# A change to a kernel

A Trainium2 kernel in raw Bass. Each change is traced through the code before it is run; then its result is given, and at the end why.

## The inputs

From the reference program:

~~~python
kernel_name = 'mk_gnn_resnorm_d2_gnn_r64_2c0baa'
~~~

The reference program's inputs, by name, type and shape:

~~~text
x: float32 [50000, 128]
src: int32 [12500]
dst: int32 [12500]
edge_attr_128: float32 [12500, 128]
L0_gnn_W_self0: float32 [128, 128]
L0_gnn_W_neigh0: float32 [128, 128]
L0_gnn_b0: float32 [128]
L0_gnn_W_self1: float32 [128, 128]
L0_gnn_W_neigh1: float32 [128, 128]
L0_gnn_b1: float32 [128]
L1_gnn_Wq: float32 [128, 512]
L1_gnn_bq: float32 [512]
L1_gnn_Wk: float32 [128, 512]
L1_gnn_bk: float32 [512]
L1_gnn_Wv: float32 [128, 512]
L1_gnn_bv: float32 [512]
L1_gnn_We: float32 [128, 512]
L1_gnn_be: float32 [512]
L1_gnn_Wskip: float32 [128, 512]
L1_gnn_bskip: float32 [512]
L1_gnn_ln_g: float32 [512]
L1_gnn_ln_b: float32 [512]
L1_gnn_Wlin: float32 [512, 128]
L1_gnn_blin: float32 [128]
~~~

## The kernel

This version passes the check below. Parts that the changes do not touch are left out, as marked.

~~~python
from contextlib import ExitStack
import concourse.bass as bass
from concourse import mybir
P = 128
F32 = mybir.dt.float32
BF16 = mybir.dt.bfloat16
I32 = mybir.dt.int32
U16 = mybir.dt.uint16
NOWHERE = 65535
ALU = mybir.AluOpType
ACT = mybir.ActivationFunctionType
AX = mybir.AxisListType
CREDIT = 16
FAR = 1000000
BIG = 1e30
EPS = 1e-5
ACT_SET = "natural_log_exp_and_others"
def gnn_kernel(nc, x, src, dst, edge_attr, Ws0, Wn0, b0, Ws1, Wn1, b1, Wq, bq, Wk, bk, Wv, bv, We, be,
               Wskip, bskip, ln_g, ln_b, Wlin, blin, out):
    N, D = x.shape
    E = src.shape[0]
    HC = Wq.shape[1]
    H = HC // D
    SCALE = float(D) ** -0.5
    R = 4
    BLK = R * P
    NBLK = -(-N // BLK)
    NT = -(-E // P)
    TAIL = E - (NT - 1) * P
    TILES = 104
    assert TILES >= NT + 3 and TILES >= NBLK + 3 and D == P and H == 4
    SUP = TILES // R
    RED = -(-N // P)
    SLOTS = (SUP - 1) * BLK
    GT, LAG, XT, XD = 7, 10, 12, 20
    x1_tab = nc.dram_tensor("x1_tab", [N + SLOTS, D], F32).ap()
    h1e_tab = nc.dram_tensor("h1e_tab", [SLOTS, D], F32).ap()
    cut_m = nc.dram_tensor("cut_m", [NT * H, 4], F32).ap()
    unused = nc.dram_tensor("unused", [17 * BLK, D], F32).ap()
    redirect = nc.dram_tensor("redirect", [RED * P, 1], I32).ap()
    with ExitStack() as ctx:
        def sb(name, shape, dt=F32):
            return ctx.enter_context(nc.sbuf_tensor(name, shape, dt))
        def bank(name):
            return ctx.enter_context(nc.psum_tensor(name, [P, 512], F32))
        def sem(name):
            return ctx.enter_context(nc.semaphore(name))
        ident = sb("ident", [P, P])
        dst_row = sb("dst_row", [P, TILES * P], U16)
        Ws0_s, Wn0_s, Ws1_s, Wn1_s = (sb(n, [P, D]) for n in ("Ws0_s", "Wn0_s", "Ws1_s", "Wn1_s"))
        Wv_s, We_s, Wskip_s = (sb(n, [P, HC]) for n in ("Wv_s", "We_s", "Wskip_s"))
# ... lines 52 to 64 left out
        crow = sb("crow", [P, D])
# ... lines 66 to 68 left out
        SRC, DST, REP, EID = range(4)
# ... lines 70 to 80 left out
        ROWS = SLOTS // P
# ... lines 82 to 85 left out
        def carve(n):
            a = carve_at[0]
            carve_at[0] += n
            assert carve_at[0] <= 2 * ROWS * P
            return big[:, a:a + n]
# ... lines 91 to 127 left out
        b_nm3 = carve(4)
        b_small_end = carve_at[0]
        carve_at[0] = 0
        d_ea = [carve(D) for _ in range(4)]
        d_x1s = [carve(D) for _ in range(4)]
        d_x1d = [carve(D) for _ in range(XD)]
        d_xT = [carve(3 * D) for _ in range(XT)]
        d_same = [carve(P) for _ in range(2)]
        d_al, d_at = carve(H * NT), carve(H * NT)
        d_sel = carve(H * TILES)
        d_vex = carve(HC)
# ... lines 139 to 159 left out
        f_x1, f_x1c, f_z, f_z1, f_t, f_sum, f_out = (carve(D) for _ in range(7))
        def head_tail(t, at):
            return t.rearrange("p (h c) -> p h c", h=H)[:, :, at]
        d_end = carve_at[0]
        a_xs = [sb(f"a_xs{k}", [P, R, D]) for k in range(4)]
        a_same = [sb(f"a_same{k}", [P, R, P]) for k in range(2)]
        a_xsT, a_mnT, a_h1dT, a_xdT = (sb(n, [P, BLK]) for n in ("a_xsT", "a_mnT", "a_h1dT", "a_xdT"))
        a_rows = [sb(f"a_rows{k}", [P, R, D]) for k in range(2)]
        a_colT, a_colH = sb("a_colT", [P, P]), sb("a_colH", [P, P])
        a_colR = sb("a_colR", [P, 2 * P])
        a_st = sb("a_st", [P, 96])
        pb = [bank(f"pb{i}") for i in range(8)]
# ... lines 172 to 177 left out
        def step(name):
            if name not in steps:
                steps[name] = phase_scope[0].enter_context(nc.semaphore(name))
            return steps[name]
        def turn_end(it, ago=0):
            return it + (CREDIT + 1 - ago)
        def made(lags, name, it, lag):
            return turn_end(it, lag - lags[name])
        def freed(lags, name, it, lag, buffers):
            return turn_end(it, lag + buffers - lags[name])
        def landed(n):
            return n * 16 + 16
        def wait_apart(eng, s, value):
            eng.wait_ge(s, value)
            eng.sem_inc(s_passed, 1)
        def credit(eng, names):
            for n in names.split():
                eng.sem_inc(step(n), CREDIT)
# ... lines 196 to 203 left out
        dma_r = [sem(f"dma_r{k}") for k in range(2)]
        dma_c = [sem(f"dma_c{k}") for k in range(4)]
        dma_cr, dma_gc = ([sem(f"{n}{k}") for k in range(2)] for n in ("dma_cr", "dma_gc"))
        dma_ea, dma_xs, dma_xd, dma_co = ([sem(f"{n}{k}") for k in range(4)]
                                          for n in ("dma_ea", "dma_xs", "dma_xd", "dma_co"))
        dma_cs = [sem(f"dma_cs{k}") for k in range(8)]
        dma_f, dma_fx, dma_fo = sem("dma_f"), sem("dma_fx"), sem("dma_fo")
# ... lines 211 to 214 left out
        LOADS = []
# ... lines 216 to 219 left out
            def ld(o, i):
                LOADS.append(1)
                sp.dma_start(o, i).then_inc(s_ld, 16)
# ... lines 223 to 248 left out
        def gather_src(g, s):
            for r in range(min(R, NT - R * s)):
                g.indirect_dma_start(out=a_xs[s % 4][:, r, :], out_offset=None, in_=x,
                                     in_offset=bass.IndirectOffsetOnAxis(ap=idx[:, SRC, R * s + r:R * s + r + 1], axis=0),
                                     bounds_check=N - 1, oob_is_err=False).then_inc(dma_a[s % 4], 16)
# ... lines 254 to 284 left out
        NLOADS = 7 + 3 + 3 + 7 + 7 + 3 + 3
        vi = [0]
        pi = [0]
        def vdone(ins):
            vi[0] += 1
            ins.then_inc(s_sv, 1)
            return vi[0]
        def pdone(ins):
            pi[0] += 1
            ins.then_inc(s_sp, 1)
            return pi[0]
# ... lines 296 to 302 left out
            def w(n):
                pe.wait_ge(s_sv, vm[n])
# ... lines 305 to 332 left out
            def sum_heads(o, lhs, rhs):
                for h in range(H):
                    t = pe.matmul(o, lhs(h), rhs(h), start=(h == 0), stop=(h == H - 1))
                return t
# ... lines 337 to 354 left out
            def d(name, ins):
                ins.then_inc(s_sv, 1)
                count[0] += 1
                assert vm[name] == count[0], name
            def w(n):
                v.wait_ge(s_sv, vm[n])
            def p(n):
                v.wait_ge(s_sp, pm[n])
# ... lines 363 to 402 left out
            def less_mean(n, b, o, at, bias):
                p(n)
                v.tensor_reduce(col_s[:, at:at + 4], pb[b][:].rearrange("p (h d) -> p h d", h=H), AX.X, ALU.add)
                v.drain()
                v.scalar_tensor_tensor(out=col_s[:, at + 4:at + 8], in0=col_s[:, at:at + 4], scalar=1.0 / D,
                                       in1=vshare[:, bias:bias + 4], op0=ALU.mult, op1=ALU.subtract)
                v.drain()
                for h in range(H):
                    t = v.tensor_scalar(o[:, h, :], pb[b][:, h * P:(h + 1) * P], col_s[:, at + 4 + h:at + 5 + h], None,
                                        ALU.subtract)
                d(n, t)
# ... lines 414 to 488 left out
            d("crow", v.tensor_tensor(crow[:], pb[7][:, P:2 * P], set_b[:, D:2 * D], ALU.add))
# ... lines 490 to 497 left out
        PT, PH, PY, PMG = pb[0], pb[1], (pb[2], pb[3]), ((pb[4], pb[5]), (pb[6], pb[7]))
        last_base = N - BLK
        def base_of(j):
            return min(j * BLK, last_base)
        def rows_of(t, b):
            if isinstance(b, int):
                return t[b:b + BLK, :].rearrange("(p r) d -> p (r d)", r=R)
            return t[bass.ds(b, BLK), :].rearrange("(p r) d -> p (r d)", r=R)
        B_LAG = dict(b_pxT=0, b_xT=0, b_ph=0, b_h1=0, b_py=1, b_s1=1, b_bn1=1, b_x1=1, b_px1T=2, b_x1T=2, b_pmg=2,
                     b_x1c=2, b_vs=3, b_var=3, b_z=3, b_e=4, b_t=4, b_w=4, b_s2=5, b_bn2=5, b_nm3=5, b_o=6)
        AHEAD = 2
# ... lines 509 to 511 left out
            def ghost():
                ghosts[0] += 1
                return unused[(ghosts[0] - 1) * BLK:ghosts[0] * BLK, :].rearrange("(p r) d -> p (r d)", r=R)
            def turn(it, u, load, x1_at, out_at, before_x1=None, before_out=None):
                if load is not None:
                    sp.wait_ge(step("b_pxT"), freed(B_LAG, "b_pxT", it, -AHEAD, 4))
                    sp.dma_start(b_x[(u + AHEAD) % 4], load).then_inc(dma_ld[(u + AHEAD) % 4], 16)
                sp.wait_ge(step("b_o"), made(B_LAG, "b_o", it, out_lag))
                if before_out:
                    sp.wait_ge(before_out[0], landed(before_out[1]))
                sp.dma_start(out_at, b_o[u % 2]).then_inc(dma_st[u], 16)
                sp.wait_ge(step("b_x1"), made(B_LAG, "b_x1", it, x1_lag))
                if before_x1:
                    sp.wait_ge(before_x1[0], landed(before_x1[1]))
                sp.dma_start(x1_at, b_x1[(u - x1_lag) % 4]).then_inc(dma_st1[u], 16)
            def edge_turn(it):
                def place(t, j):
                    return rows_of(t, base_of(j)) if 0 <= j < NBLK else ghost()
                n = ((it - 1) % 4, (it - 1) // 4 + 1)
                turn(it, it % 4, rows_of(x, base_of(it + AHEAD)) if it + AHEAD < TILES else None,
                     place(x1_tab, it - x1_lag), place(out, it - out_lag),
                     (dma_st1[n[0]], n[1]) if it - x1_lag == NBLK - 1 else None,
                     (dma_st[n[0]], n[1]) if it - out_lag == NBLK - 1 else None)
# ... lines 535 to 582 left out
        def mv(t):
            return t.rearrange("p (r s) -> p r s", s=2)
# ... lines 585 to 676 left out
            def x1c(it, u):
                g.wait_ge(step("b_x1"), made(B_LAG, "b_x1", it, 2))
                g.wait_ge(step("b_z"), freed(B_LAG, "b_z", it, 2, 2))
                g.tensor_tensor(b_x1c[u % 2].rearrange("p (r d) -> p r d", r=R),
                                b_x1[(u - 2) % 4].rearrange("p (r d) -> p r d", r=R),
                                cl[:].rearrange("p (a d) -> p a d", a=1).to_broadcast([P, R, D]),
                                ALU.add).then_inc(step("b_x1c"), 1)
            def node_row(t):
                where = idx[:, DST, t:t + 1] if t < NT else tail_i[:, 0:1]
                g.indirect_dma_start(out=ypart[:, t, :], out_offset=None, in_=x,
                                     in_offset=bass.IndirectOffsetOnAxis(ap=where, axis=0),
                                     bounds_check=N - 1, oob_is_err=False).then_inc(dma_y[t % 4], 16)
            def redirect_rows(where, rows, k):
                g.indirect_dma_start(out=redirect, out_offset=bass.IndirectOffsetOnAxis(ap=where, axis=0), in_=rows,
                                     in_offset=None, bounds_check=N - 1, oob_is_err=False).then_inc(dma_p[k], 16)
# ... lines 692 to 728 left out
        NG = NT // R + 1
        LAST = NG - 1
        assert NT % R == 2 and NG * BLK <= SLOTS
        def after(eng, name, j):
            if not isinstance(j, int) or j >= 0:
                eng.wait_ge(step(name), j + 1)
        def after_apart(eng, name, j):
            if not isinstance(j, int) or j >= 0:
                wait_apart(eng, step(name), j + 1)
        def landed_before(eng, s, n):
            if not isinstance(n, int) or n > 0:
                eng.wait_ge(s, n * 16)
        def blocks(t):
            return t.rearrange("p (r d) -> p r d", r=R)
        def tile_of(t, r):
            return t[:, r * P:(r + 1) * P]
        def four_rows(row):
            return row.rearrange("p (a d) -> p a d", a=1).to_broadcast([P, R, D])
        def run_matrices(v, ph, s):
            after(v, ph + "_pmT", s - 2)
            for r in range(min(R, NT - R * s)):
                t = R * s + r
                m = v.tensor_scalar(a_same[s % 2][:, r, :], dst_row[:, t * P:(t + 1) * P], dst_f[:, t + 1:t + 2],
                                    rdeg[:, t:t + 1], ALU.is_equal, ALU.mult)
            m.then_inc(step(ph + "_mat"), 1)
        def edge_columns(v, ph, s, mT):
            n = min(R, NT - R * s)
            after(v, ph + "_mnT", s)
            v.tensor_copy(a_colT[:, R * s:R * s + n], blocks(mT)[:, 0:n, P - 1])
            v.tensor_copy(a_colH[:, R * s:R * s + n], blocks(mT)[:, 0:n, 0]).then_inc(step(ph + "_col"), 1)
        def split_means(pe, ph, o):
            after(pe, ph + "_col", LAST)
            pe.transpose(pb[1][:, 0:P], a_colT[:], ident[:])
            pe.transpose(pb[1][:, P:2 * P], a_colH[:], ident[:]).then_inc(step(ph + "_pcol"), 1)
            pe.wait_ge(step(ph + "_colR"), 1)
            pe.matmul(o, a_colR[:, 0:P], split_T[:, 1:P + 1], start=True, stop=False)
            pe.matmul(o, a_colR[:, P:2 * P], split_H[:, 1:P + 1], start=False, stop=True).then_inc(step(ph + "_pspl"), 1)
        def split_act(act, ph, o, mT):
            act.wait_ge(step(ph + "_pcol"), 1)
            act.activation(a_colR[:], pb[1][:, 0:2 * P], ACT.Copy).then_inc(step(ph + "_colR"), 1)
            act.wait_ge(step(ph + "_pspl"), 1)
            act.activation(tile_of(mT, NT % R), o, ACT.Copy).then_inc(step(ph + "_spl"), 1)
        def means(pe, s, o, rows):
            for r in range(min(R, NT - R * s)):
                t = pe.matmul(tile_of(o, r), rows(r), a_same[s % 2][:, r, :], start=True, stop=True)
            return t
        def a_pool(g):
            for s in range(4, NG):
                after(g, "a_pmT", s - 4)
                gather_src(g, s)
        def a_dve(v):
            run_matrices(v, "a", 0)
            for s in range(NG + 1):
# ... lines 782 to 785 left out
                if s >= 1:
                    yp = ypart[:, R * (s - 1):R * s, :]
                    after(v, "a_py", s - 1)
                    v.tensor_tensor(yp, blocks(pb[7][:]), yp, ALU.add).then_inc(step("a_yp"), 1)
                    after(v, "a_prow", s - 1)
                    landed_before(v, dma_r[(s - 1) % 2], (s - 1) // 2)
                    v.tensor_tensor(a_rows[(s - 1) % 2][:], blocks(pb[0][:]), four_rows(nb0[:]),
                                    ALU.add).then_inc(step("a_rows"), 1)
                if s < NG:
                    after(v, "a_ph1s", s)
                    v.tensor_tensor(h1s[:, R * s:R * s + R, :], blocks(pb[5][:]), four_rows(nb0[:]),
                                    ALU.max).then_inc(step("a_h1s"), 1)
        def a_act(act):
            for s in range(NG + 1):
# ... lines 800 to 803 left out
                if s < NG:
                    after(act, "a_pxs", s)
                    after(act, "a_ph1s", s - 1)
                    act.activation(a_xsT[:], pb[2][:], ACT.Copy).then_inc(step("a_xsT"), 1)
                    n = min(R, NT - R * s) * P
                    after(act, "a_pmT", s)
                    after(act, "a_ph1d", s - 1)
                    after(act, "a_col", s - 1)
                    act.activation(a_mnT[:, 0:n], pb[4][:, 0:n], ACT.Copy).then_inc(step("a_mnT"), 1)
                    after(act, "a_pxd", s)
                    act.activation(a_xdT[:], pb[3][:], ACT.Copy).then_inc(step("a_xdT"), 1)
                    if s == LAST:
                        split_act(act, "a", tile_of(pb[4], NT % R), a_mnT[:])
        def a_pe(pe):
            for k in range(4):
                pe.wait_ge(dma_y[k], 16 * len(range(k, NT + 1, 4)))
            for s in range(NG + 1):
                if s < NG:
                    pe.wait_ge(dma_a[s % 4], 16 * sum(min(R, NT - R * q) for q in range(s % 4, s + 1, 4)))
                    after(pe, "a_xsT", s - 1)
                    for r in range(R):
# ... lines 825 to 827 left out
                    after(pe, "a_mnT", s - 1)
                    means(pe, s, pb[4], lambda r: a_xs[s % 4][:, r, :]).then_inc(step("a_pmT"), 1)
                if s >= 1:
                    after(pe, "a_h1d", s - 1)
# ... lines 832 to 845 left out
                if s < NG:
# ... lines 847 to 857 left out
                    if s == LAST:
                        pe.wait_ge(step("a_spl"), 1)
                    pe.matmul(pb[6][:], Wn0_s[:], a_mnT[:], start=False, stop=True).then_inc(step("a_ph1d"), 1)
        def store_rows(sp, name, queues, tab, base):
            for s in range(NG):
                after(sp, name, s)
                sp.dma_start(tab[base + s * BLK:base + (s + 1) * BLK, :].rearrange("(r p) d -> p r d", p=P),
                             a_rows[s % 2][:]).then_inc(queues[s % 2], 16)
            for k in range(2):
                sp.wait_ge(queues[k], 16 * len(range(k, NG, 2)))
        def a_sync(sp):
            store_rows(sp, "a_rows", dma_r, h1e_tab, 0)
        def c_pool(g):
            for s in range(NG):
                landed_before(g, dma_c[s % 4], R * (s // 4))
                after(g, "c_pmT", s - 2)
                for r in range(min(R, NT - R * s)):
                    t = R * s + r
                    g.indirect_dma_start(out=h1s[:, t, :], out_offset=None, in_=h1e_tab,
                                         in_offset=bass.IndirectOffsetOnAxis(ap=hidx[:, t:t + 1], axis=0),
                                         bounds_check=SLOTS - 1, oob_is_err=False).then_inc(dma_c[s % 4], 16)
        c_mnT = (a_mnT, a_xsT)
        c_stat = (a_st[:, 0:24], a_st[:, 64:88])
        MT, YB = (pb[2], pb[3]), (pb[4], pb[5])
        def four(j):
            return ypart[:, R * j:R * j + R, :]
        def c_pe(pe):
            for s in range(NG + 1):
                if s < NG:
                    pe.wait_ge(dma_c[s % 4], 16 * sum(min(R, NT - R * q) for q in range(s % 4, s + 1, 4)))
                    after(pe, "c_mat", s)
                    after(pe, "c_mnT", s - 2)
                    means(pe, s, MT[s % 2], lambda r: h1s[:, R * s + r, :]).then_inc(step("c_pmT"), 1)
                    if s == LAST:
                        split_means(pe, "c", tile_of(MT[s % 2], NT % R))
                if s >= 1:
                    j = s - 1
                    after(pe, "c_y", j - 2)
                    after(pe, "c_mnT", j)
                    if j == LAST:
                        pe.wait_ge(step("c_spl"), 1)
                    for r in range(R):
                        t = pe.matmul(tile_of(YB[j % 2], r), tile_of(c_mnT[j % 2], r), Wn1_s[:], start=True, stop=True)
                    t.then_inc(step("c_py"), 1)
        def c_act(act):
            for s in range(NG + 2):
                if s < NG:
                    n = min(R, NT - R * s) * P
                    after(act, "c_pmT", s)
                    after(act, "c_py", s - 2)
                    after(act, "c_col", s - 2)
                    act.activation(c_mnT[s % 2][:, 0:n], MT[s % 2][:, 0:n], ACT.Copy).then_inc(step("c_mnT"), 1)
                if s == LAST:
                    split_act(act, "c", tile_of(MT[s % 2], NT % R), c_mnT[s % 2][:])
                if s >= 2:
                    j = s - 2
                    after(act, "c_bn", j)
                    act.activation(a_st[:, 32:36], mv(a_st[:, 24:32])[:, :, 1], ACT.Ln, bias=eps[:, 0:1]).then_inc(step("c_l"), 1)
                    after(act, "c_l", j)
                    after(act, "c_n0", j - 1)
                    act.activation(a_st[:, 36:40], a_st[:, 32:36], ACT.Exp, scale=-0.5).then_inc(step("c_r"), 1)
                    after(act, "c_nm", j)
                    landed_before(act, dma_cr[j % 2], j // 2)
                    for r in range(R):
                        t = act.activation(a_rows[j % 2][:, r, :], ypart[:, R * j + r, :], ACT.Identity,
                                           scale=a_st[:, 36 + r:37 + r], bias=a_st[:, 40 + r:41 + r])
                    t.then_inc(step("c_x1"), 1)
        def c_dve(v):
            run_matrices(v, "c", 0)
            for s in range(NG + 2):
                if s < NG:
                    if s + 1 < NG:
                        run_matrices(v, "c", s + 1)
                    v.tensor_tensor(four(s), four(s), four_rows(crow[:]), ALU.add).then_inc(step("c_yc"), 1)
                    edge_columns(v, "c", s, c_mnT[s % 2][:])
                if s >= 2:
                    j = s - 2
                    after(v, "c_r", j)
                    v.scalar_tensor_tensor(out=a_st[:, 44:48], in0=mv(a_st[:, 24:32])[:, :, 0], scalar=-1.0,
                                           in1=a_st[:, 36:40], op0=ALU.mult, op1=ALU.mult).then_inc(step("c_n0"), 1)
                    after(v, "c_n0", j)
                    after(v, "c_x1", j - 1)
                    v.tensor_scalar(a_st[:, 40:44], a_st[:, 44:48], 1.0, None, ALU.add).then_inc(step("c_nm"), 1)
                if 1 <= s <= NG:
                    j = s - 1
                    after(v, "c_py", j)
                    after(v, "c_yc", j)
                    v.tensor_tensor(four(j), blocks(YB[j % 2][:]), four(j), ALU.add).then_inc(step("c_y"), 1)
                    after(v, "c_y", j)
                    for r in range(R):
                        t = v.bn_stats(c_stat[j % 2][:, 6 * r:6 * r + 6], ypart[:, R * j + r, :])
                    t.then_inc(step("c_st"), 1)
                    after_apart(v, "c_st", j)
                    after_apart(v, "c_l", j - 1)
                    for r in range(R):
                        t = v.bn_aggr(a_st[:, 24 + 2 * r:26 + 2 * r], c_stat[j % 2][:, 6 * r:6 * r + 6])
                    t.then_inc(step("c_bn"), 1)
        def c_sync(sp):
            store_rows(sp, "c_x1", dma_cr, x1_tab, N)
        TB, OTB, PB, GB, VB, OB0, OB1, LB = pb
        OB = (OB0, OB1)
        LY = LB[:, 0:D]
        MEAN, VAR, RS = 0, 1, 2
        def hs(t, h):
            return t[:, h * D:(h + 1) * D]
        D_TURNS = NT + LAG + 3
        GROUPS = -(-NT // GT)
        def live(j):
            return 0 <= j < NT
        def ends_group(j):
            return live(j) and (j % GT == GT - 1 or j == NT - 1)
        def rows_in(g):
            return H * min(GT, NT - GT * g)
        def saves(k, c, step_, skip):
            return len([j for j in range(k, c + 1, step_) if j != skip]) if c >= k else 0
        def saved(eng, queues, n, c):
            if c >= 0:
                k = c % n
                eng.wait_ge(queues[k], 16 * (saves(k, c, n, NT - 1) + saves(k, c, n, 0)))
        def d_sync(sp):
            def load(j):
                n = TAIL if j == NT - 1 else P
                after(sp, "d_pT", j - 4)
                sp.dma_start(d_ea[j % 4][0:n, :], edge_attr[j * P:j * P + n, :]).then_inc(dma_ea[j % 4], 16)
            def save(c):
                after(sp, "d_on", c)
                if c < NT - 1:
                    sp.dma_start(f_T[c:c + 1, :], d_on[c % 4][P - 1:P, :]).then_inc(dma_co[c % 4], 16)
                    sp.dma_start(f_s[c:c + 1, 0:4], scr[c % 8][P - 1:P, :]).then_inc(dma_cs[c % 8], 16)
                if c > 0:
                    sp.dma_start(f_H[c - 1:c, :], d_on[c % 4][0:1, :]).then_inc(dma_co[c % 4], 16)
                    sp.dma_start(f_s[c - 1:c, 4:8], scr[c % 8][0:1, :]).then_inc(dma_cs[c % 8], 16)
            for j in range(3):
                load(j)
            sp.dma_start(f_x1, x1_tab[N + NT * P:N + NT * P + P, :]).then_inc(dma_fx, 16)
            for it in range(D_TURNS):
                c = it - LAG - 1
                if live(it + 3):
                    load(it + 3)
                if c == 0:
                    sp.wait_ge(step("f_init"), 1)
                if live(c):
                    save(c)
                if ends_group(it - 4):
                    g = (it - 4) // GT
                    n = rows_in(g)
                    after(sp, "g_cut", g)
                    sp.dma_start(cut_m[H * GT * g:H * GT * g + n, :], g_cut[g % 2][0:n, :]).then_inc(dma_gc[g % 2], 16)
                if it == NT + 4:
                    for k in range(2):
                        sp.wait_ge(dma_gc[k], 16 * len(range(k, GROUPS, 2)))
                    sp.wait_ge(step("f_init"), 1)
                    both = cut_m.rearrange("(t h) c -> t (h c)", h=H)
                    sp.dma_start(f_mt[0:NT - 1, :], both[0:NT - 1, :]).then_inc(dma_f, 16)
                    sp.dma_start(f_mh[0:NT - 1, :], both[1:NT, :]).then_inc(dma_f, 16)
        def d_pool(g):
            def gather(j):
                after(g, "d_pT", j - 4)
                after(g, "d_al", j - XD)
                after(g, "d_x1c", j - XD)
                after(g, "d_w", j - XD)
                for a, o, q in ((0, d_x1s[j % 4], dma_xs[j % 4]), (1, d_x1d[j % XD], dma_xd[j % 4])):
                    g.indirect_dma_start(out=o, out_offset=None, in_=x1_tab,
                                         in_offset=bass.IndirectOffsetOnAxis(ap=look[:, a, j:j + 1], axis=0),
                                         bounds_check=N + SLOTS - 1, oob_is_err=False).then_inc(q, 16)
            for j in range(2):
                gather(j)
            for it in range(D_TURNS):
                if live(it + 2):
                    gather(it + 2)
                if live(it - LAG):
                    j = it - LAG
                    g.wait_ge(dma_xd[j % 4], 16 * (j // 4 + 1))
                    after(g, "d_z", j - 4)
                    g.tensor_tensor(d_x1c[j % 4], d_x1d[j % XD], cl[:], ALU.add).then_inc(step("d_x1c"), 1)
                if live(it - LAG - 3):
                    j = it - LAG - 3
                    after(g, "d_o2", j)
                    g.indirect_dma_start(out=out, out_offset=bass.IndirectOffsetOnAxis(ap=idx[:, REP, j:j + 1], axis=0),
                                         in_=d_out[j % 4], in_offset=None, bounds_check=N - 1,
                                         oob_is_err=False).then_inc(dma_o[j % 4], 16)
                if it == NT:
                    g.wait_ge(dma_fx, 16)
                    g.tensor_tensor(f_x1c, f_x1, cl[:], ALU.add).then_inc(step("f_x1c"), 1)
            g.wait_ge(step("f_out"), 1)
            g.indirect_dma_start(out=out, out_offset=bass.IndirectOffsetOnAxis(ap=split_i[:], axis=0),
                                 in_=f_out, in_offset=None, bounds_check=N - 1, oob_is_err=False).then_inc(dma_fo, 16)
            for u in range(4):
                g.wait_ge(dma_o[u], 16 * len(range(u, NT, 4)))
            g.wait_ge(dma_fo, 16)
        FOL = ((VB, 0), (VB, 1), (VB, 2), (OB0, 0), (OB0, 1), (OB0, 2), (OB1, 0), (OB1, 1), (OB1, 2), (OTB, 0), (OTB, 1),
               (OTB, 2), (LB, 0), (LB, 1))
        def d_pe(pe):
            def X(b, a):
                return d_xT[b % XT][:, a * D:(a + 1) * D]
# ... lines 1053 to 1060 left out
            for it in range(D_TURNS):
                a, b, c = it, it - LAG, it - LAG - 1
                if ends_group(a - 4):
                    g = (a - 4) // GT
                    n = rows_in(g)
                    after(pe, "g_row", g)
                    pe.transpose(GB[:, 2 * P:2 * P + n], g_at[0:n, :], ident[0:n, 0:n]).then_inc(step("g_pat"), 1)
                if live(a):
                    pe.wait_ge(dma_ea[a % 4], 16 * (a // 4 + 1))
                    pe.wait_ge(dma_xs[a % 4], 16 * (a // 4 + 1))
                    pe.wait_ge(dma_xd[a % 4], 16 * (a // 4 + 1))
                    after(pe, "d_xT", a - 1)
                    for i, s_ in enumerate((d_x1s[a % 4], d_x1d[a % XD], d_ea[a % 4])):
                        t = pe.transpose(TB[:, i * P:(i + 1) * P], s_, ident[:])
                    t.then_inc(step("d_pT"), 1)
                if live(b):
                    if b == 0:
                        pe.wait_ge(step("g_fol"), 5)
                    after(pe, "d_vex", b - 1)
                    pe.matmul(VB[:], X(b, 0), Wv_s[:], start=True, stop=False)
                    pe.matmul(VB[:], X(b, 2), We_s[:], start=False, stop=True).then_inc(step("d_pV"), 1)
                    after(pe, "d_on", b - 2)
                    pe.matmul(OB[b % 2][:], X(b, 1), Wskip_s[:], start=True, stop=False)
                if ends_group(a - 1):
# ... lines 1085 to 1087 left out
                    after(pe, "g_at", g - 1)
                    pe.transpose(GB[0:n, 0:P], d_al[:, H * GT * g:H * GT * g + n], ident[:]).then_inc(step("g_pal"), 1)
                if live(c):
                    after(pe, "d_on", c)
# ... lines 1092 to 1095 left out
                if live(a):
                    after(pe, "d_xT", a)
                    after(pe, "d_al", a - 1)
                    pe.matmul(PB[:], X(a, 0), Aqk_s[:], start=True, stop=False)
                    pe.matmul(PB[:], X(a, 2), Aqe_s[:], start=False, stop=True).then_inc(step("d_pP"), 1)
                if live(b):
                    after(pe, "d_same", b)
                    after(pe, "d_vex", b)
                    pe.matmul(OB[b % 2][:], d_same[b % 2], d_vex, start=False, stop=True).then_inc(step("d_pN"), 1)
                if live(c):
                    after(pe, "d_onT", c)
# ... lines 1107 to 1116 left out
                if it == NT + 8:
                    pe.wait_ge(step("f_w"), 1)
                    pe.matmul(GB[:, 0:H], f_same, f_w[:, 0:H], start=True, stop=False)
                    pe.matmul(GB[:, 0:H], f_same, f_w[:, H:2 * H], start=False, stop=True).then_inc(step("f_pL"), 1)
            pe.wait_ge(step("f_vT"), 1)
            pe.matmul(VB[:], f_same, f_vT, start=True, stop=False)
            pe.wait_ge(step("f_vH"), 1)
            pe.matmul(VB[:], f_same, f_vH, start=False, stop=True).then_inc(step("f_pN"), 1)
            pe.wait_ge(step("f_on"), 1)
            for h in range(H):
# ... lines 1127 to 1133 left out
        def d_act(act):
            for it in range(D_TURNS):
                a, b, c, d = it, it - LAG, it - LAG - 1, it - LAG - 2
                if live(a):
                    after(act, "d_pT", a)
                    after(act, "d_pN", a - XT)
                    act.activation(d_xT[a % XT], TB[:, 0:3 * P], ACT.Copy).then_inc(step("d_xT"), 1)
                if live(c):
                    after(act, "d_nm", c)
                    after(act, "d_pO", c - 4)
# ... lines 1144 to 1150 left out
                if ends_group(a - 4):
                    g = (a - 4) // GT
                    n = rows_in(g)
                    after(act, "g_pat", g)
                    act.activation(d_at[:, H * GT * g:H * GT * g + n], GB[:, 2 * P:2 * P + n], ACT.Copy).then_inc(step("g_at"), 1)
                if live(b):
                    after(act, "g_at", b // GT)
                    after(act, "d_pV", b)
                    after(act, "d_pN", b - 1)
                    for h in range(H):
                        t = act.activation(hs(d_vex, h), hs(VB, h), ACT.Copy, scale=d_at[:, H * b + h:H * b + h + 1])
                    t.then_inc(step("d_vex"), 1)
                if live(d):
                    after(act, "d_bn2", d)
                    act.activation(d_lw2, d_mv2[:, 1:2], ACT.Ln, bias=eps[:, 0:1]).then_inc(step("d_ln2"), 1)
                    after(act, "d_ln2", d)
                    act.activation(d_rs2, d_lw2, ACT.Exp, scale=-0.5).then_inc(step("d_rs2"), 1)
                if live(c):
                    after(act, "d_pO", c)
                    after(act, "d_pY", c - 1)
                    act.activation(d_onT, OTB[:], ACT.Copy).then_inc(step("d_onT"), 1)
                if ends_group(a - 1):
                    g = (a - 1) // GT
# ... lines 1174 to 1184 left out
                if live(b):
                    after(act, "d_bn", b)
                    act.activation(d_lw, scr[b % 8][:, VAR:VAR + 1], ACT.Ln, bias=eps[:, 0:1]).then_inc(step("d_ln"), 1)
                    after(act, "d_ln", b)
                    act.activation(scr[b % 8][:, RS:RS + 1], d_lw, ACT.Exp, scale=-0.5).then_inc(step("d_rs"), 1)
            act.wait_ge(step("f_sw"), 1)
            for h in range(H):
# ... lines 1192 to 1195 left out
            act.wait_ge(step("f_ln"), 1)
            act.activation(f_rs, f_lw, ACT.Exp, scale=-0.5).then_inc(step("f_rs"), 1)
            act.wait_ge(step("f_nm"), 1)
            act.activation(f_on, VB[:], ACT.Identity, scale=f_rs, bias=f_nm).then_inc(step("f_on"), 1)
            act.wait_ge(step("f_pO"), 1)
            act.activation(f_onT, OTB[:], ACT.Copy).then_inc(step("f_onT"), 1)
# ... lines 1202 to 1209 left out
        def d_dve(v):
# ... lines 1211 to 1228 left out
            def follow(t, g, n, fwd):
                row = t[0:n, g * (P + 1):(g + 1) * (P + 1)]
                return row[:, 0:P] if fwd else row[:, 1:P + 1][:, ::-1]
            def maxima(g, n):
                after(v, "g_pal", g)
                after(v, "g_row", g - 1)
                v.tensor_tensor_scan(g_f[0:n, :], follow(g_msk, g, n, True), GB[0:n, 0:P], 0.0, ALU.add,
                                     ALU.max).then_inc(step("g_f"), 1)
                after(v, "g_f", g)
                v.tensor_tensor_scan(g_m[0:n, ::-1], follow(g_msk, g, n, False), g_f[0:n, ::-1], 0.0, ALU.add,
                                     ALU.max).then_inc(step("g_m"), 1)
                after(v, "g_m", g)
                after(v, "g_ex", g - 1)
                v.tensor_tensor(g_d[0:n, :], GB[0:n, 0:P], g_m[0:n, :], ALU.subtract).then_inc(step("g_sub"), 1)
            def sums(g, n):
                after(v, "g_ex", g)
                v.tensor_tensor_scan(g_f[0:n, :], follow(g_fol, g, n, True), g_ex[0:n, :], 0.0, ALU.mult,
                                     ALU.add).then_inc(step("g_s"), 1)
                after(v, "g_s", g)
                v.tensor_tensor_scan(g_den[0:n, ::-1], follow(g_fol, g, n, False), g_f[0:n, ::-1], 0.0, ALU.mult,
                                     ALU.max).then_inc(step("g_den"), 1)
            def shares(g, n):
                after(v, "g_den", g)
                v.reciprocal(g_r[0:n, :], g_den[0:n, :]).then_inc(step("g_r"), 1)
                landed_before(v, dma_gc[g % 2], g // 2)
                v.tensor_copy(g_cut[g % 2][0:n, 0:2], g_m[0:n, 0:P:P - 1])
                v.tensor_copy(g_cut[g % 2][0:n, 2:4], g_den[0:n, 0:P:P - 1]).then_inc(step("g_cut"), 1)
                after(v, "g_r", g)
                after(v, "g_pat", g - 1)
                v.tensor_tensor(g_at[0:n, :], g_ex[0:n, :], g_r[0:n, :], ALU.mult).then_inc(step("g_row"), 1)
            for it in range(D_TURNS):
# ... lines 1260 to 1272 left out
                    after(v, "d_pN", b - 2)
                    v.tensor_scalar(d_same[b % 2], dst_row[:, b * P:(b + 1) * P], dst_f[:, b + 1:b + 2], None,
                                    ALU.is_equal).then_inc(step("d_same"), 1)
                if live(d):
                    after(v, "d_e", d)
                    v.scalar_tensor_tensor(out=d_t, in0=d_e, scalar=1.0, in1=d_z[d % 2], op0=ALU.min,
                                           op1=ALU.max).then_inc(step("d_t"), 1)
                    after(v, "d_t", d)
                    after(v, "d_o2", d - 2)
                    v.tensor_tensor(d_w[d % 2], d_t, d_x1d[d % XD], ALU.add).then_inc(step("d_w"), 1)
                    after(v, "d_w", d)
                    v.bn_stats(d_st2, d_w[d % 2]).then_inc(step("d_s2"), 1)
# ... lines 1285 to 1393 left out
_INS = ['x', 'src', 'dst', 'edge_attr_128', 'L0_gnn_W_self0', 'L0_gnn_W_neigh0', 'L0_gnn_b0', 'L0_gnn_W_self1',
# ... lines 1395 to 1397 left out
_OUTS = [((50000, 128), 'float32')]
def kernel(**inputs):
# ... lines 1400 to 1405 left out
    for name in _INS:
        a = _np.ascontiguousarray(inputs[name])
        arrays[f"in_{name}_dram"] = a
        args.append(nc.dram_tensor(f"in_{name}_dram", a.shape, _mybir.dt.from_np(a.dtype), kind="ExternalInput").ap())
    for i, (shape, dtype) in enumerate(_OUTS):
        dt = _mybir.dt.from_np(_np.dtype(dtype))
        args.append(nc.dram_tensor(f"out_{i}_dram", shape, dt, kind="ExternalOutput").ap())
# ... lines 1413 to 1416 left out
~~~

## The check

Each version is built for the chip and then run in the instruction-level simulator with its race detector on. The run must end, and the outputs must be finite and agree with the reference within bounds. A version can fail by a data race, a semaphore race, a deadlock, NaN or inf, wrong values, a read of memory that it has not written, or a refusal by the build. The simulator fills memory that was never written with NaN and refuses most reads of bytes that still belong to an earlier tile.

## Change 1, to the kernel above

~~~diff
--- before.py
+++ after.py
@@ -35,6 +35,8 @@
     GT, LAG, XT, XD = 7, 10, 12, 20
     x1_tab = nc.dram_tensor("x1_tab", [N + SLOTS, D], F32).ap()
     h1e_tab = nc.dram_tensor("h1e_tab", [SLOTS, D], F32).ap()
+    ve_tab = nc.dram_tensor("ve_tab", [NT * P, HC], F32).ap()
+    eT_tab = nc.dram_tensor("eT_tab", [NT * P, D], F32).ap()
     cut_m = nc.dram_tensor("cut_m", [NT * H, 4], F32).ap()
     unused = nc.dram_tensor("unused", [17 * BLK, D], F32).ap()
     redirect = nc.dram_tensor("redirect", [RED * P, 1], I32).ap()
@@ -128,7 +130,6 @@
         b_nm3 = carve(4)
         b_small_end = carve_at[0]
         carve_at[0] = 0
-        d_ea = [carve(D) for _ in range(4)]
         d_x1s = [carve(D) for _ in range(4)]
         d_x1d = [carve(D) for _ in range(XD)]
         d_xT = [carve(3 * D) for _ in range(XT)]
@@ -165,6 +166,9 @@
         a_same = [sb(f"a_same{k}", [P, R, P]) for k in range(2)]
         a_xsT, a_mnT, a_h1dT, a_xdT = (sb(n, [P, BLK]) for n in ("a_xsT", "a_mnT", "a_h1dT", "a_xdT"))
         a_rows = [sb(f"a_rows{k}", [P, R, D]) for k in range(2)]
+        c_ve = [sb(f"c_ve{k}", [P, HC]) for k in range(4)]
+        d_ve = [t[:] for t in c_ve]
+        d_vs = [t[:].rearrange("p r d -> p (r d)") for t in a_same]
         a_colT, a_colH = sb("a_colT", [P, P]), sb("a_colH", [P, P])
         a_colR = sb("a_colR", [P, 2 * P])
         a_st = sb("a_st", [P, 96])
@@ -204,6 +208,14 @@
         dma_r = [sem(f"dma_r{k}") for k in range(2)]
         dma_c = [sem(f"dma_c{k}") for k in range(4)]
         dma_cr, dma_gc = ([sem(f"{n}{k}") for k in range(2)] for n in ("dma_cr", "dma_gc"))
+        def dma_ce(k):
+            return step(f"dma_ce{k}")
+        def dma_et(k):
+            return step(f"dma_et{k}")
+        def dma_vs(k):
+            return step(f"dma_vs{k}")
+        def dma_ve(k):
+            return step(f"dma_ve{k}")
         dma_ea, dma_xs, dma_xd, dma_co = ([sem(f"{n}{k}") for k in range(4)]
                                           for n in ("dma_ea", "dma_xs", "dma_xd", "dma_co"))
         dma_cs = [sem(f"dma_cs{k}") for k in range(8)]
@@ -787,6 +799,8 @@
                     yp = ypart[:, R * (s - 1):R * s, :]
                     after(v, "a_py", s - 1)
                     v.tensor_tensor(yp, blocks(pb[7][:]), yp, ALU.add).then_inc(step("a_yp"), 1)
+                    after(v, "a_yp", s - 1)
+                    v.tensor_tensor(yp, yp, four_rows(crow[:]), ALU.add).then_inc(step("a_yc"), 1)
                     after(v, "a_prow", s - 1)
                     landed_before(v, dma_r[(s - 1) % 2], (s - 1) // 2)
                     v.tensor_tensor(a_rows[(s - 1) % 2][:], blocks(pb[0][:]), four_rows(nb0[:]),
@@ -878,7 +892,15 @@
                                          bounds_check=SLOTS - 1, oob_is_err=False).then_inc(dma_c[s % 4], 16)
         c_mnT = (a_mnT, a_xsT)
         c_stat = (a_st[:, 0:24], a_st[:, 64:88])
-        MT, YB = (pb[2], pb[3]), (pb[4], pb[5])
+        MT, YB, TE, VE = (pb[2], pb[3]), (pb[4], pb[5]), pb[0], (pb[6], pb[7])
+        c_ea, c_eT = a_xs[0:2], a_xs[2:4]
+        def tiles_of(s):
+            return range(min(R, NT - R * s))
+        def attr_out(eng, copy, s, r):
+            t = R * s + r
+            after(eng, f"c_pve{r % 2}", t // 2)
+            landed_before(eng, dma_vs(t % 4), t // 4)
+            copy(c_ve[t % 4][:], VE[r % 2][:]).then_inc(step(f"c_ve{r % 2}"), 1)
         def four(j):
             return ypart[:, R * j:R * j + R, :]
         def c_pe(pe):
@@ -890,6 +912,11 @@
                     means(pe, s, MT[s % 2], lambda r: h1s[:, R * s + r, :]).then_inc(step("c_pmT"), 1)
                     if s == LAST:
                         split_means(pe, "c", tile_of(MT[s % 2], NT % R))
+                    pe.wait_ge(dma_ce(s % 2), 16 * loads_of(s))
+                    after(pe, "c_eT", s - 1)
+                    for r in tiles_of(s):
+                        t = pe.transpose(tile_of(TE, r), c_ea[s % 2][:, r, :], ident[:])
+                    t.then_inc(step("c_pea"), 1)
                 if s >= 1:
                     j = s - 1
                     after(pe, "c_y", j - 2)
@@ -899,6 +926,11 @@
                     for r in range(R):
                         t = pe.matmul(tile_of(YB[j % 2], r), tile_of(c_mnT[j % 2], r), Wn1_s[:], start=True, stop=True)
                     t.then_inc(step("c_py"), 1)
+                if s < NG:
+                    after(pe, "c_eT", s)
+                    for r in tiles_of(s):
+                        after(pe, f"c_ve{r % 2}", (R * s + r) // 2 - 1)
+                        pe.matmul(VE[r % 2][:], c_eT[s % 2][:, r, :], We_s[:], start=True, stop=True).then_inc(step(f"c_pve{r % 2}"), 1)
         def c_act(act):
             for s in range(NG + 2):
                 if s < NG:
@@ -907,6 +939,11 @@
                     after(act, "c_py", s - 2)
                     after(act, "c_col", s - 2)
                     act.activation(c_mnT[s % 2][:, 0:n], MT[s % 2][:, 0:n], ACT.Copy).then_inc(step("c_mnT"), 1)
+                    after(act, "c_pea", s)
+                    after(act, "c_pve1", (R * s) // 2 - 1)
+                    landed_before(act, dma_et(s % 2), s // 2)
+                    act.activation(c_eT[s % 2][:].rearrange("p r d -> p (r d)")[:, 0:n], TE[:, 0:n],
+                                   ACT.Copy).then_inc(step("c_eT"), 1)
                 if s == LAST:
                     split_act(act, "c", tile_of(MT[s % 2], NT % R), c_mnT[s % 2][:])
                 if s >= 2:
@@ -922,13 +959,15 @@
                         t = act.activation(a_rows[j % 2][:, r, :], ypart[:, R * j + r, :], ACT.Identity,
                                            scale=a_st[:, 36 + r:37 + r], bias=a_st[:, 40 + r:41 + r])
                     t.then_inc(step("c_x1"), 1)
+                if s < NG:
+                    for r in tiles_of(s)[0::2]:
+                        attr_out(act, lambda o, i: act.activation(o, i, ACT.Copy), s, r)
         def c_dve(v):
             run_matrices(v, "c", 0)
             for s in range(NG + 2):
                 if s < NG:
                     if s + 1 < NG:
                         run_matrices(v, "c", s + 1)
-                    v.tensor_tensor(four(s), four(s), four_rows(crow[:]), ALU.add).then_inc(step("c_yc"), 1)
                     edge_columns(v, "c", s, c_mnT[s % 2][:])
                 if s >= 2:
                     j = s - 2
@@ -941,19 +980,60 @@
                 if 1 <= s <= NG:
                     j = s - 1
                     after(v, "c_py", j)
-                    after(v, "c_yc", j)
                     v.tensor_tensor(four(j), blocks(YB[j % 2][:]), four(j), ALU.add).then_inc(step("c_y"), 1)
                     after(v, "c_y", j)
                     for r in range(R):
                         t = v.bn_stats(c_stat[j % 2][:, 6 * r:6 * r + 6], ypart[:, R * j + r, :])
                     t.then_inc(step("c_st"), 1)
+                if s < NG:
+                    attr_out(v, v.tensor_copy, s, 1)
+                if 1 <= s <= NG:
+                    j = s - 1
                     after_apart(v, "c_st", j)
                     after_apart(v, "c_l", j - 1)
                     for r in range(R):
                         t = v.bn_aggr(a_st[:, 24 + 2 * r:26 + 2 * r], c_stat[j % 2][:, 6 * r:6 * r + 6])
                     t.then_inc(step("c_bn"), 1)
+                if s < NG and 3 in tiles_of(s):
+                    attr_out(v, v.tensor_copy, s, 3)
+        def loads_of(s):
+            return sum(1 if (q + 1) * BLK <= E else NT - R * q for q in range(s % 2, s + 1, 2))
         def c_sync(sp):
-            store_rows(sp, "c_x1", dma_cr, x1_tab, N)
+            def load(s):
+                after(sp, "c_pea", s - 2)
+                if (s + 1) * BLK <= E:
+                    sp.dma_start(c_ea[s % 2][:], edge_attr[s * BLK:(s + 1) * BLK, :].rearrange("(r p) d -> p r d", p=P)
+                                 ).then_inc(dma_ce(s % 2), 16)
+                else:
+                    for r in tiles_of(s):
+                        at = s * BLK + r * P
+                        n = min(P, E - at)
+                        sp.dma_start(c_ea[s % 2][0:n, r, :], edge_attr[at:at + n, :]).then_inc(dma_ce(s % 2), 16)
+            for s in range(2):
+                load(s)
+            for s in range(NG + 2):
+                if s < NG:
+                    n = len(tiles_of(s))
+                    after(sp, "c_eT", s)
+                    sp.dma_start(eT_tab[s * BLK:s * BLK + n * P, :].rearrange("(r p) d -> p r d", p=P),
+                                 c_eT[s % 2][:, 0:n, :]).then_inc(dma_et(s % 2), 16)
+                    if s + 2 < NG:
+                        load(s + 2)
+                if s >= 2:
+                    j = s - 2
+                    after(sp, "c_x1", j)
+                    sp.dma_start(x1_tab[N + j * BLK:N + (j + 1) * BLK, :].rearrange("(r p) d -> p r d", p=P),
+                                 a_rows[j % 2][:]).then_inc(dma_cr[j % 2], 16)
+                if s < NG:
+                    for r in tiles_of(s):
+                        i = R * s + r
+                        after(sp, f"c_ve{r % 2}", i // 2)
+                        sp.dma_start(ve_tab[i * P:(i + 1) * P, :], c_ve[i % 4][:]).then_inc(dma_vs(i % 4), 16)
+            for k in range(2):
+                sp.wait_ge(dma_cr[k], 16 * len(range(k, NG, 2)))
+                sp.wait_ge(dma_et(k), 16 * len(range(k, NG, 2)))
+            for k in range(4):
+                sp.wait_ge(dma_vs(k), 16 * len(range(k, NT, 4)))
         TB, OTB, PB, GB, VB, OB0, OB1, LB = pb
         OB = (OB0, OB1)
         LY = LB[:, 0:D]
@@ -976,9 +1056,11 @@
                 eng.wait_ge(queues[k], 16 * (saves(k, c, n, NT - 1) + saves(k, c, n, 0)))
         def d_sync(sp):
             def load(j):
-                n = TAIL if j == NT - 1 else P
-                after(sp, "d_pT", j - 4)
-                sp.dma_start(d_ea[j % 4][0:n, :], edge_attr[j * P:j * P + n, :]).then_inc(dma_ea[j % 4], 16)
+                after(sp, "d_pP", j - XT)
+                sp.dma_start(d_xT[j % XT][:, 2 * D:3 * D], eT_tab[j * P:(j + 1) * P, :]).then_inc(dma_ea[j % 4], 16)
+            def load_values(j):
+                after(sp, "d_vs", j - 4)
+                sp.dma_start(d_ve[j % 4], ve_tab[j * P:(j + 1) * P, :]).then_inc(dma_ve(j % 4), 16)
             def save(c):
                 after(sp, "d_on", c)
                 if c < NT - 1:
@@ -994,6 +1076,8 @@
                 c = it - LAG - 1
                 if live(it + 3):
                     load(it + 3)
+                if live(it - LAG + 3):
+                    load_values(it - LAG + 3)
                 if c == 0:
                     sp.wait_ge(step("f_init"), 1)
                 if live(c):
@@ -1066,19 +1150,17 @@
                     after(pe, "g_row", g)
                     pe.transpose(GB[:, 2 * P:2 * P + n], g_at[0:n, :], ident[0:n, 0:n]).then_inc(step("g_pat"), 1)
                 if live(a):
-                    pe.wait_ge(dma_ea[a % 4], 16 * (a // 4 + 1))
                     pe.wait_ge(dma_xs[a % 4], 16 * (a // 4 + 1))
                     pe.wait_ge(dma_xd[a % 4], 16 * (a // 4 + 1))
                     after(pe, "d_xT", a - 1)
-                    for i, s_ in enumerate((d_x1s[a % 4], d_x1d[a % XD], d_ea[a % 4])):
+                    for i, s_ in enumerate((d_x1s[a % 4], d_x1d[a % XD])):
                         t = pe.transpose(TB[:, i * P:(i + 1) * P], s_, ident[:])
                     t.then_inc(step("d_pT"), 1)
                 if live(b):
                     if b == 0:
                         pe.wait_ge(step("g_fol"), 5)
-                    after(pe, "d_vex", b - 1)
-                    pe.matmul(VB[:], X(b, 0), Wv_s[:], start=True, stop=False)
-                    pe.matmul(VB[:], X(b, 2), We_s[:], start=False, stop=True).then_inc(step("d_pV"), 1)
+                    after(pe, "d_vs", b - 1)
+                    pe.matmul(VB[:], X(b, 0), Wv_s[:], start=True, stop=True).then_inc(step("d_pV"), 1)
                     after(pe, "d_on", b - 2)
                     pe.matmul(OB[b % 2][:], X(b, 1), Wskip_s[:], start=True, stop=False)
                 if ends_group(a - 1):
@@ -1097,6 +1179,7 @@
                     after(pe, "d_xT", a)
                     after(pe, "d_al", a - 1)
                     pe.matmul(PB[:], X(a, 0), Aqk_s[:], start=True, stop=False)
+                    pe.wait_ge(dma_ea[a % 4], 16 * (a // 4 + 1))
                     pe.matmul(PB[:], X(a, 2), Aqe_s[:], start=False, stop=True).then_inc(step("d_pP"), 1)
                 if live(b):
                     after(pe, "d_same", b)
@@ -1137,7 +1220,7 @@
                 if live(a):
                     after(act, "d_pT", a)
                     after(act, "d_pN", a - XT)
-                    act.activation(d_xT[a % XT], TB[:, 0:3 * P], ACT.Copy).then_inc(step("d_xT"), 1)
+                    act.activation(d_xT[a % XT][:, 0:2 * P], TB[:, 0:2 * P], ACT.Copy).then_inc(step("d_xT"), 1)
                 if live(c):
                     after(act, "d_nm", c)
                     after(act, "d_pO", c - 4)
@@ -1155,10 +1238,10 @@
                     act.activation(d_at[:, H * GT * g:H * GT * g + n], GB[:, 2 * P:2 * P + n], ACT.Copy).then_inc(step("g_at"), 1)
                 if live(b):
                     after(act, "g_at", b // GT)
-                    after(act, "d_pV", b)
+                    after(act, "d_vs", b)
                     after(act, "d_pN", b - 1)
                     for h in range(H):
-                        t = act.activation(hs(d_vex, h), hs(VB, h), ACT.Copy, scale=d_at[:, H * b + h:H * b + h + 1])
+                        t = act.activation(hs(d_vex, h), hs(d_vs[b % 2], h), ACT.Copy, scale=d_at[:, H * b + h:H * b + h + 1])
                     t.then_inc(step("d_vex"), 1)
                 if live(d):
                     after(act, "d_bn2", d)
@@ -1273,6 +1356,10 @@
                     after(v, "d_pN", b - 2)
                     v.tensor_scalar(d_same[b % 2], dst_row[:, b * P:(b + 1) * P], dst_f[:, b + 1:b + 2], None,
                                     ALU.is_equal).then_inc(step("d_same"), 1)
+                    after(v, "d_pV", b)
+                    v.wait_ge(dma_ve(b % 4), 16 * (b // 4 + 1))
+                    after(v, "d_vex", b - 2)
+                    v.tensor_tensor(d_vs[b % 2], VB[:], d_ve[b % 4], ALU.add).then_inc(step("d_vs"), 1)
                 if live(d):
                     after(v, "d_e", d)
                     v.scalar_tensor_tensor(out=d_t, in0=d_e, scalar=1.0, in1=d_z[d % 2], op0=ALU.min,
~~~

### Trace

1. The diff, hunk by hunk.
- Tables: adds DRAM `ve_tab` [NT*P, 512] and `eT_tab` [NT*P, 128].
- Carve: drops `d_ea`, which moves the later `d_*` slices of `big` down by 512 floats.
- SBUF: adds `c_ve` (4 x 2 KiB). `d_ve` aliases it and `d_vs` aliases `a_same`.
- Semaphores: `dma_ce`, `dma_et`, `dma_vs` and `dma_ve`, made through `step`.
- `a_dve`: the crow add moves here from `c_dve` (`a_yc`).
- Phase c names: `TE`=pb[0], `VE`=pb[6],pb[7], `c_ea`=a_xs[0:2], `c_eT`=a_xs[2:4], plus `attr_out`.
- `c_pe`, `c_act`, `c_dve`: transpose of attributes, copy to `c_eT`, matmul by `We_s`, copy to `c_ve`.
- `c_sync`: loads attributes, stores eT, x1 and ve, and has final waits.
- `d_sync`: `load` fills the third part of `d_xT` under `d_pP`; `load_values` fills `d_ve`.
- `d_pe`: two transposes instead of three, one V matmul, and the `dma_ea` wait moves before the `Aqe_s` matmul.
- `d_act`, `d_dve`: a copy of 2P columns, and a new add VB + `d_ve` into `d_vs`, which feeds `d_vex`.

2. Sizes. N=50000 gives NBLK=98. `NT % R == 2` and `TILES >= NT + 3` allow NT=98, and so NG=25 and SLOTS=12800; NT=98 is used below as a worked value. SBUF grows by 8 KiB. The full total cannot be formed because the declarations in lines 52 to 85 are partly left out.

3. The crow add. The write is `v.tensor_tensor(yp, yp, four_rows(crow[:]), ALU.add)` after `after(v, "a_yp", s - 1)`, so the same-engine read-after-write has its wait. It runs for s=1..25, covering groups 0..24, the same set that `c_dve` covered. `crow` is made in the setup by `d("crow", ...)`. The phase boundary that separates a from c is left out. The arithmetic changes only in its order of addition. Closed on the printed lines.

4. Attribute loads in phase c. `load(0)` and `load(1)` go to different buffers and semaphores. `load(2)` waits `c_pea` >= 1, and PE waited `dma_ce(0)` >= 16 before that. At s=2, `loads_of(2)`=2, so the wait is for 32. At s=24, if E is not a multiple of BLK, the two tile loads give 12+2=14 loads, a wait for 224. Does the partial last tile expose unwritten rows? `c_ea[0][:, 1, :]` was filled whole by load(22), and its rows past the tail are finite. Closed by `after(sp, "c_pea", s - 2)`.

5. `TE` and `c_eT`. PE overwrites pb[0] after `c_eT` s-1, and ACT reads it after `c_pea` s. ACT overwrites `c_eT[s % 2]` after `c_pve1` reaches 2s, which covers all matmuls through s-1 because matmuls complete in program order. It also waits for `dma_et(s % 2)` >= 16*(s//2), covering the store of s-2. At s=2 those values are 4 and 16. pb[0], pb[1], pb[2..5] and pb[6..7] have separate uses, so no bank is shared.

6. `VE` and `c_ve`. Tile t=4s+r. For t=6, ACT waits `c_pve0` >= 4 and `dma_vs(2)` >= 16. PE waits `c_ve0` >= 3 before its matmul. Even tiles are copied only by ACT and odd ones only by DVE, so each of `c_ve0` and `c_ve1` has one producer. SP stores tile t after `c_ve{t%2}` reaches t//2+1. At s=24 only r=0 and r=1 exist: `[0::2]` gives r=0 on ACT, and DVE takes r=1. Balanced.

7. Could phase c lock up? At s, ACT does mnT, eT, and norm block j=s-2, then `attr_out`. DVE gives `c_nm` for s-2 before its own `attr_out`. PE gives r=0 and r=1 once `c_eT` s is there. DVE's r=3 needs r=2, which needs ACT's r=0 copy; that stands after `c_x1` s-2. SP stores x1 of s-2 before the ve stores of s, and the ACT wait `dma_cr` for j needs only j-2. No cycle. The final SP waits cover 13 and 12 stores for `dma_et` and `len(range(k, NT, 4))` for `dma_vs`, so the tables have landed when SP leaves the phase.

8. Layout. `c_eT[:, r, :]` holds channels on partitions and edges on columns. `eT_tab` rows are `(r p)`, so rows j*P..j*P+127 are the transposed tile j, which is what `d_xT[...][:, 2 * D:3 * D]` expects. `ve_tab` rows match too. Both are written for all NT tiles.

9. Buffer life of the third part of `d_xT` in phase d. The printed reader is `X(a, 2)` in the `Aqe_s` matmul, which increments `d_pP`. Slot j%12 is refilled after `d_pP` j-12. ACT now writes only columns 0:2P. The bytes are safe.

10. The semaphore of the same loads. The write is `.then_inc(dma_ea[j % 4], 16)` with four semaphores, but the guard is now `after(sp, "d_pP", j - XT)` with XT=12. Before, `d_pT` j-4 meant that PE had already waited for load j-4 on that semaphore. Can load 4 now be in flight with load 0?

11. SP by hand. The prologue issues loads 0, 1, 2 and then the `f_x1` load. it=0 issues load 3 (3-12<0, no wait). it=1 issues load 4, with no wait. it=2..8 issue loads 5..11, also with no wait from `load`. `load_values(it - 7)` starts at it=7 and has no wait for j<4. `save` starts at it=11, and `g_cut` is first waited at it=10. Nothing before it=9 stops SP, so loads 0, 4 and 8 can all be in flight on `dma_ea[0]`.

12. The wait is `pe.wait_ge(dma_ea[a % 4], 16 * (a // 4 + 1))`. At a=0 it is >= 16, and either load 0 or load 4, or a mixture of their parts, can meet it. The Trainium skill, "DMA: Bandwidth & Descriptors", says that two in-flight DMAs sharing a semaphore can pass such a wait before the first has fully landed, and that one queue does not order completions. Nothing printed orders load 4 after PE's first wait.

13. Does it heal later? In a middle trip, at it=40, load 43 waits `d_pP` 31, meaning >= 32. Load 39 has the same semaphore and PE may not have waited for it yet; load 35 likewise. SP's other brakes include `save(c)` at c=29, which requires `d_on` 29. The last load is 97, issued at it=94 after `d_pP` 85; loads 93 and 89 on `dma_ea[1]` can still be pending. The overlap remains throughout.

14. The comparable streams. `gather(j)` keeps `after(g, "d_pT", j - 4)` although `d_x1d` has 20 slots, so `dma_xd[j % 4]` has one generation outstanding. `load_values(j)` waits `d_vs` j-4, which follows DVE's `dma_ve(b % 4)` wait. Only `dma_ea` lost this link.

15. The new V path. DVE writes `d_vs[b % 2]` after `d_pV` b, `dma_ve(b % 4)` and `d_vex` b-2; ACT reads after `d_vs` b; PE overwrites VB after `d_vs` b-1. The tail use of VB by `f_same` follows `d_vex` 97, which implies `d_vs` 97. The add takes one PSUM and one SBUF input and writes fp32 SBUF, which is legal. Parts of `d_pe` and `d_act` are left out; no printed line conflicts.

16. Weighing. Phase c closes everywhere in print. The fault is in phase d: `dma_ea[0]` receives increments from loads 0 and 4 with no order between load 4 and PE's wait for 16. It stands in the program order of SP itself and does not depend on unseen lines. The same event could let PE read an unlanded part of `d_xT`, but it is first a wait that different increments can meet. The forecast is a semaphore race on `dma_ea`.

Verdict before the run: it fails with a semaphore race (chance of passing: 6 in 100).

### Result

The version deadlocked.

~~~text
DeadlockException: Deadlock detected!
simulate(): machine quiescent with 14 timeline(s) still parked — deadlock:
  Core 0: PE waits for ACT, ACT waits for PE.
  The program has branches, so an instruction said to be still to come may never run.
  Core 0: PE is stuck at I-5925 (Matmult, kernel.py:776): c_colR (Sem245) is 0 and must be >= 1. ACT I-6526 (Activation, kernel.py:780) would add 1, but comes 2 instructions after I-6523, where ACT is stuck.
  Core 0: ACT is stuck at I-6523 (EventSemaphore, just before kernel.py:945): c_pea (Sem227) is 24 and must be >= 25. PE I-5930 (Matmult, kernel.py:918) would add 1, but comes 4 instructions after I-5925, where PE is stuck.
  Core 0: SP is stuck at I-4896 (DMACopy, kernel.py:1018): c_eT (Sem225) is 24 and must be >= 25. ACT I-6524 (Activation, kernel.py:945) would add 1, but comes 1 instruction after I-6523, where ACT is stuck.
  Core 0: PL is stuck at I-7419 (EventSemaphore, just before kernel.py:1474): barrier_Pool_Activation_PE_DVE_SP_gather (Sem96) is 0 and must be >= 4. SP I-7416 (Drain) would add 1, but comes 11 instructions after I-4896, where SP is stuck; 15 more instructions would add to it.
  Core 0: DVE is stuck at I-7358 (TensorScalarPtr, kernel.py:975): c_r (Sem250) is 22 and must be >= 23. ACT I-6533 (Activation, kernel.py:955) would add 1, but comes 6 instructions after I-6
~~~

## Trying a fix

At turn 24, PE stands in `split_means` waiting for `c_colR` (0, needs 1). ACT makes it in `split_act`, but first waits at the `c_eT` copy for `c_pea` (24, needs 25). The change put the transposes that raise `c_pea` behind `split_means`, so each engine waits for the other; SP and DVE wait on ACT. The message is cut at DVE. PE must transpose before splitting; ACT's order can stay, since its copy does not need the split. Steps 10 to 13 also stand: under `d_pP` j-12, loads j-4 and j share `dma_ea` in flight. Load j must follow PE's wait for load j-4, which `d_pP` j-4 proves.

~~~diff
--- before.py
+++ after.py
@@ -911,6 +911,4 @@
                     after(pe, "c_mnT", s - 2)
                     means(pe, s, MT[s % 2], lambda r: h1s[:, R * s + r, :]).then_inc(step("c_pmT"), 1)
-                    if s == LAST:
-                        split_means(pe, "c", tile_of(MT[s % 2], NT % R))
                     pe.wait_ge(dma_ce(s % 2), 16 * loads_of(s))
                     after(pe, "c_eT", s - 1)
@@ -918,4 +916,6 @@
                         t = pe.transpose(tile_of(TE, r), c_ea[s % 2][:, r, :], ident[:])
                     t.then_inc(step("c_pea"), 1)
+                    if s == LAST:
+                        split_means(pe, "c", tile_of(MT[s % 2], NT % R))
                 if s >= 1:
                     j = s - 1
@@ -1057,5 +1057,5 @@
         def d_sync(sp):
             def load(j):
-                after(sp, "d_pP", j - XT)
+                after(sp, "d_pP", j - 4)
                 sp.dma_start(d_xT[j % XT][:, 2 * D:3 * D], eT_tab[j * P:(j + 1) * P, :]).then_inc(dma_ea[j % 4], 16)
             def load_values(j):
~~~

PE raises `c_pea` to 25 before waiting for `c_colR`; ACT then copies `c_eT` and enters `split_act`. In phase d, load j follows the `dma_ea` wait for load j-4, and `d_pP` j-4 also covers slot reuse at j-12. No count or space changes. The risk is phase d, not yet reached: DVE now waits for `d_pV`, while PE may first need `g_row`, whose place in DVE's left-out lines is unknown. A pass is more likely than not. Chance of passing: 72 in 100.

The patched version passed the check.

The run, which was in the simulator and not on a chip, confirms that the reordered PE queue ends the deadlock. The patch cures both faults and keeps the change's new path. The `d_pP` hunk gives up SP's freedom to load further ahead of PE within the 12 slots. No run tested that hunk alone, since the failing run stopped before phase d. The printed lines show no other place to mend.

## Why change 1 failed

The deciding rule comes from the code and the message: two engines lock when each stands at a wait whose increment the other issues only after its own wait. Before the change nothing between the `c_mnT` copy and `split_act` needed later PE work, so the same lines were safe.

A chip would hang too. The Trainium skill, "TensorE: Matmul & The Clock Gate", lets PE pull only weight loads ahead and keeps matmuls in program order, so the transposes cannot overtake.

The trace in hindsight. Step 7 went wrong. It declared "No cycle" after walking ACT as "mnT, eT, and norm block", leaving out `split_act` on ACT and `split_means` on PE. Only the ordinary groups were ordered.

The `dma_ea` fault of steps 10 to 12 is real by the code and the skill's DMA page. The failing run did not reach it, because phase c stopped first; the patched version removes it with `after(sp, "d_pP", j - 4)`.

Step 13 overstates it. `load_values(32)` at it=39 waits for `d_vs` 28, which follows `d_pV` 28 in PE's turn 38, so PE had passed its `dma_ea` waits up to load 37. Load 35 was therefore already waited for, and only 39 could be pending beside 43. Likewise 89 was done before load 97, and only 93 remained. So the try's words that steps 10 to 13 stand go too far for step 13; the overlap of loads j-4 and j, on which the patch rests, is real.

Step 3 is also wrong that the order of addition changes: `crow` was already added after `pb[7]` and before `YB`, and it still is, only in an earlier phase. That slip has no bearing on the deadlock. Step 16 repeats step 7's error in saying that phase c closes everywhere, and so it forecast the phase d fault instead of the deadlock that comes first.

To carry over. When new work with its own wait is put around a handshake between engines, write out the queues of the engines involved, also for a group that alone runs extra steps, such as the last. Then check that no wait's increment stands behind another wait that itself depends, directly or through further engines, on something after the first wait.
